# Attention start-up: constant operand rows set by memset, first placement split by heads, PE kept busy, early jobs reordered

A Trainium2 kernel in raw Bass, reviewed for correctness before it was run.

## The reference

~~~python
import numpy as np
import jax
import jax.numpy as jnp
def _softmax(x, axis=-1):
    return jax.nn.softmax(x, axis=axis)
def _gelu(x):
    return jax.nn.gelu(x, approximate=True)
def _silu(x):
    return jax.nn.silu(x)
def _sigmoid(x):
    return jax.nn.sigmoid(x)
def _layernorm(x, axis=-1, eps=1e-05):
    m = jnp.mean(x, axis=axis, keepdims=True)
    v = jnp.var(x, axis=axis, keepdims=True)
    return (x - m) / jnp.sqrt(v + eps)
def _scatter_add(tgt, idx, src, axis=0):
    return tgt.at[idx].add(src)
def _segment_sum(src, seg, n):
    return jax.ops.segment_sum(src, seg, n)
kernel_name = 'mk_sandwich_d1_jaxref_r4_190b6e'
def setup_inputs(seed: int=0):
    np.random.seed(seed)
    _w = jnp.asarray
    def _L0_attn_setup():
        import jax, jax.numpy as jnp
        import numpy as np
        H = 16
        def rotate_half(x):
            x1 = x[..., ::2]
            x2 = x[..., 1::2]
            return jnp.concatenate((-x2, x1), axis=-1)
        def rope_cache(n, hd):
            freqs = 10000.0 ** (-jnp.arange(0, hd, 2, dtype=jnp.float32) / hd)
            angles = jnp.arange(n, dtype=jnp.float32)[:, None] * freqs
            sin = jnp.sin(angles)
            cos = jnp.cos(angles)
            sin = jnp.stack([sin, sin], axis=-1).reshape(n, hd)
            cos = jnp.stack([cos, cos], axis=-1).reshape(n, hd)
            return (sin, cos)
        key = jax.random.key(seed)
        k1, k2, k3 = jax.random.split(key, 3)
        dim, inner = (256, 256)
        x = jax.random.normal(k1, (2, 512, dim), dtype=jnp.float32)
        w_qkv = jax.random.normal(k2, (dim, 3 * inner), dtype=jnp.float32) * dim ** (-0.5)
        w_out = jax.random.normal(k3, (inner, dim), dtype=jnp.float32) * inner ** (-0.5)
        b_out = jnp.zeros((dim,), dtype=jnp.float32)
        return {'x': x, 'w_qkv': w_qkv, 'w_out': w_out, 'b_out': b_out}
    _L0_attn_in = _L0_attn_setup()
    def _L0_ffn_setup():
        import jax, jax.numpy as jnp
        import numpy as np
        TOP_K = 2
        key = jax.random.key(seed)
        ks = jax.random.split(key, 7)
        B, L, D, H, E, S = (2, 512, 256, 128, 16, 512)
        s = lambda fan_in: (1.0 / np.sqrt(fan_in)).astype(np.float32)
        return {'x': jax.random.normal(ks[0], (B, L, D), jnp.float32), 'gate_w': jax.random.normal(ks[1], (E, D), jnp.float32) * s(D), 'w1': jax.random.normal(ks[2], (E, H, D), jnp.float32) * s(D), 'w2': jax.random.normal(ks[3], (E, D, H), jnp.float32) * s(H), 'sfc1': jax.random.normal(ks[4], (S, D), jnp.float32) * s(D), 'sfc2': jax.random.normal(ks[5], (S, D), jnp.float32) * s(D), 'sfc3': jax.random.normal(ks[6], (D, S), jnp.float32) * s(S)}
    _L0_ffn_in = _L0_ffn_setup()
    _d = {'L0_attn_x': _L0_attn_in['x'], 'L0_attn_w_qkv': _L0_attn_in['w_qkv'], 'L0_attn_w_out': _L0_attn_in['w_out'], 'L0_attn_b_out': _L0_attn_in['b_out'], 'L0_ffn_gate_w': _L0_ffn_in['gate_w'], 'L0_ffn_w1': _L0_ffn_in['w1'], 'L0_ffn_w2': _L0_ffn_in['w2'], 'L0_ffn_sfc1': _L0_ffn_in['sfc1'], 'L0_ffn_sfc2': _L0_ffn_in['sfc2'], 'L0_ffn_sfc3': _L0_ffn_in['sfc3']}
    _x0 = _d['L0_attn_x']
    _d['L0_attn_x'] = jax.random.normal(jax.random.fold_in(jax.random.key(seed), 1), (8, 512, 256), dtype=_x0.dtype)
    del _x0
    return _d
def reference(L0_attn_x, L0_attn_w_qkv, L0_attn_w_out, L0_attn_b_out, L0_ffn_gate_w, L0_ffn_w1, L0_ffn_w2, L0_ffn_sfc1, L0_ffn_sfc2, L0_ffn_sfc3):
    def _L0_attn_ref(x, w_qkv, w_out, b_out):
        import jax, jax.numpy as jnp
        import numpy as np
        H = 16
        def rotate_half(x):
            x1 = x[..., ::2]
            x2 = x[..., 1::2]
            return jnp.concatenate((-x2, x1), axis=-1)
        def rope_cache(n, hd):
            freqs = 10000.0 ** (-jnp.arange(0, hd, 2, dtype=jnp.float32) / hd)
            angles = jnp.arange(n, dtype=jnp.float32)[:, None] * freqs
            sin = jnp.sin(angles)
            cos = jnp.cos(angles)
            sin = jnp.stack([sin, sin], axis=-1).reshape(n, hd)
            cos = jnp.stack([cos, cos], axis=-1).reshape(n, hd)
            return (sin, cos)
        b, n, dim = x.shape
        qkv = x @ w_qkv
        q, k, v = jnp.split(qkv, 3, axis=-1)
        heads = lambda t: t.reshape(b, n, H, -1).transpose(0, 2, 1, 3)
        q, k, v = (heads(q), heads(k), heads(v))
        hd = q.shape[-1]
        sin, cos = rope_cache(n, hd)
        q = q * cos + rotate_half(q) * sin
        k = k * cos + rotate_half(k) * sin
        scale = hd ** (-0.5)
        dots = jnp.einsum('bhid,bhjd->bhij', q, k) * scale
        attn = jax.nn.softmax(dots, axis=-1)
        out = jnp.einsum('bhij,bhjd->bhid', attn, v)
        out = out.transpose(0, 2, 1, 3).reshape(b, n, H * hd)
        return out @ w_out + b_out
    def _L0_ffn_ref(x, gate_w, w1, w2, sfc1, sfc2, sfc3):
        import jax, jax.numpy as jnp
        import numpy as np
        TOP_K = 2
        B, L, D = x.shape
        E = gate_w.shape[0]
        shared = jnp.einsum('bls,ds->bld', jax.nn.silu(jnp.einsum('bld,sd->bls', x, sfc1)) * jnp.einsum('bld,sd->bls', x, sfc2), sfc3)
        logits = jnp.einsum('bld,ed->ble', x, gate_w)
        top_w, top_idx = jax.lax.top_k(logits, TOP_K)
        top_w = jax.nn.softmax(top_w, axis=-1)
        xf = x.reshape(-1, D)
        T = xf.shape[0]
        idx = top_idx.reshape(T, TOP_K)
        wk = top_w.reshape(T, TOP_K)
        dispatch = jnp.zeros((T, E), xf.dtype).at[jnp.arange(T)[:, None], idx].add(wk)
        h = jax.nn.silu(jnp.einsum('td,ehd->teh', xf, w1))
        moe = jnp.einsum('teh,te,edh->td', h, dispatch, w2)
        return moe.reshape(B, L, D) + shared
    x = L0_attn_x
    x = x + _layernorm(_L0_attn_ref(_layernorm(x, axis=-1), L0_attn_w_qkv, L0_attn_w_out, L0_attn_b_out), axis=-1)
    x = x + _layernorm(_L0_ffn_ref(_layernorm(x, axis=-1), L0_ffn_gate_w, L0_ffn_w1, L0_ffn_w2, L0_ffn_sfc1, L0_ffn_sfc2, L0_ffn_sfc3), axis=-1)
    return x
_drawn_inputs = setup_inputs
def setup_inputs(seed=0):
    import zlib
    import numpy as np
    out = dict(_drawn_inputs(seed))
    spreads = {'L0_attn_b_out': (0.0, 0.1)}
    factors = {}
    for name, (base, spread) in spreads.items():
        noise = np.random.default_rng([zlib.crc32(name.encode()), seed]).standard_normal(out[name].shape)
        drawn = base * np.exp(spread * noise) if base else spread * noise
        out[name] = jnp.asarray(drawn.astype(out[name].dtype))
    for name, factor in factors.items():
        out[name] = (out[name] * factor).astype(out[name].dtype)
    return out
~~~

## The kernel before

This version passed the check below.

Parts that the change does not touch are left out, as marked.

~~~python
import math
import concourse.bass as bass
from concourse import mybir
from contextlib import ExitStack
B, N, D, H, HD = 8, 512, 256, 16, 16
P = 128
QT = N // P
DC = D // P
GH = 4
ROW = D + 2
PADS = 2 * B * N
NT = B * QT
E, HID = 16, 128
S = 512
SC = S // P
TILES = 2 * NT + E
REGION = NT * P + P
RECORDS = E * REGION + E * P
W1, W2 = 0, E * DC * HID
S1 = W2 + E * D
S2, S3 = S1 + DC * S, S1 + 2 * DC * S
ALL = S3 + SC * D
CHUNKS = ALL // N + 2
NG = H // GH
NGT = B * NG
EPS = 1e-5
# ... lines 27 to 30 left out
ALU = mybir.AluOpType
ACT = mybir.ActivationFunctionType
AX = mybir.AxisListType
def attention(nc, ctx, x_in, w_qkv, cos_in, sin_in, ident_in, turns, rows_in, split, later_weights, X, O_rows, ident, pad,
              banks, held_parts, qk, v_first, halves, norm_parts, ahead):
    def sb(name, shape, dt=F32):
        return ctx.enter_context(nc.sbuf_tensor(name, shape, dt))
    def sem(name):
        return ctx.enter_context(nc.semaphore(name))
    w_hi, w_lo, xt_hi, xt_lo = held_parts
    stats, meanvar, vareps, rstd = norm_parts
    cos = sb("cos", [P, QT, HD])
    sin = sb("sin", [P, QT, HD])
    late = O_rows[:, NT - 4:NT, :].rearrange("p t d -> p (t d)")
    chunk = [sb("chunk", [P, N])[:, :], late[:, 0:N]]
    chunk_hi = [sb("chunk_hi", [P, N], F32R)[:, :], late[:, N:2 * N].bitcast(F32R)]
    one_rows, zero_rows = chunk[0][0:HD, :], chunk_hi[0][0:HD, :].bitcast(F32)
    O = O_rows[:, :, 0:D]
    qk_raw = [sb(f"qk_raw{i}", [P, 2 * D]) for i in range(2)]
    scratch = sb("scratch", [P, QT * D])
    xn = scratch[:, :].rearrange("p (t d) -> p t d", d=D)
    rope_a, rope_b = scratch[:, 0:2 * D], scratch[:, 2 * D:4 * D]
    v_aug = [v_first, sb("v_aug1", [P, QT, H, 2 * HD])]
# ... lines 54 to 66 left out
    rden = sb("rden", [P, N // 32])
    score, ring, av, misc = banks[0], banks[1:3], banks[3], banks[4]
    DOUBLE = NGT * 8 - 14
    def score_of(R):
        return ring[0] if R > DOUBLE and R % 2 else score
    held = sem("held")
    filled, x_first, x_second, x_third, x_rest, w_loaded, tables = (
        sem(x) for x in "filled x_first x_second x_third x_rest w_loaded tables".split())
    w_hi_done, w_split, consts, rows_set, ones_v, stats_done, aggr_done = (
        sem(x) for x in "w_hi_done w_split consts rows_set ones_v stats_done aggr_done".split())
    var_done, rstd_done, xn_done, xt_ps, xth_done, xtl_done = (
        sem(x) for x in "var_done rstd_done xn_done xt_ps xth_done xtl_done".split())
    qk_ps, qk_out, v_ps, v_done, rope_part, rope_part_v, rope_sum, qk_done = (
        sem(x) for x in "qk_ps qk_out v_ps v_done rope_part rope_part_v rope_sum qk_done".split())
    turn_ps, high_done, low_done, nat_ps, max_done, nm_hi, nm_done = (
        sem(x) for x in "turn_ps high_done low_done nat_ps max_done nm_hi nm_done".split())
    mt_ps, mt_done, sc_ps, exp_done, av_ps, av_read, rden_done, on_done, o_done = (
        sem(x) for x in "mt_ps mt_done sc_ps exp_done av_ps av_read rden_done on_done o_done".split())
    chunk_high, chunk_low = (sem(x) for x in "chunk_high chunk_low".split())
    chunk_in, chunk_out = ([sem(f"{x}{i}") for i in range(2)] for x in ("chunk_in", "chunk_out"))
    stored, placed = ([sem(f"{x}{k}") for k in "qk"] for x in ("stored", "placed"))
    max_placed = [sem(f"max_placed{i}") for i in range(2)]
    x_v = x_in.rearrange("b (t p) d -> p (b t) d", p=P)
    w_v = w_qkv.rearrange("(c p) n -> p c n", p=P)
    FIRST_CHUNK = 2
    FILLED_AT = (4, 8, 12, 16)
    chunk_at = lambda G: G - FIRST_CHUNK if 0 <= G - FIRST_CHUNK < CHUNKS else None
    LEAD = 14
    ROUNDS = [(G, r) for G in range(-5, NGT) for r in range(8)]
    TAIL = [(NGT, r) for r in range(4)]
# ... lines 97 to 103 left out
        return (Ga, kt) if 0 <= Ga < NGT else None
    places = [misc[:, :], av[:, :], score[:, 0, :], score[:, 1, :], *(ring[i][:, a, :] for i in range(2) for a in range(2))]
    AHEAD_OF_ROUNDS = [
        ("xt", 0, 0, 0), ("xt", 0, 1, 1), ("qk", 0, 0, 2), ("qk", 0, 1, 3), ("qk", 0, 2, 4), ("qk", 0, 3, 5), ("v", 0, 0, 0), ("v", 0, 1, 1),
        ("turn", 0, 0, 6), ("turn", 0, 1, 7), ("xt", 1, 0, 0), ("xt", 1, 1, 1), ("turn", 1, 0, 4), ("turn", 1, 1, 5),
        ("qk", 1, 0, 2), ("qk", 1, 1, 3), ("qk", 1, 2, 0), ("qk", 1, 3, 1)]
    LAST_AHEAD = (-2, 3)
    FIRST_BY_VECTOR = (1, 2, 3)
    def copied(b, t):
        return b * QT + t + 1 - len(FIRST_BY_VECTOR) * min(b, 1)
    STEADY = {(0, 1): ("v", 4, 0), (0, 5): ("turn", 4, 0), (0, 7): ("turn", 4, 1), (1, 1): ("v", 3, 1), (1, 5): ("xt", 7, 0),
              (1, 7): ("xt", 7, 1), (2, 1): ("turn", 2, 2), (2, 5): ("turn", 2, 3), (2, 7): ("qk", 6, 0), (3, 1): ("qk", 5, 1),
              (3, 5): ("qk", 5, 2), (3, 7): ("qk", 5, 3)}
    def misc_at(G, r):
        if r == (3 if G < 0 or G % NG else 4):
            return ("m", G + 1, 0) if 0 <= G + 1 < NGT else None
# ... lines 120 to 126 left out
    MISC = [(G, r, misc_at(G, r)) for G, r in ROUNDS if misc_at(G, r)]
    MISC_BEFORE = {now[2]: before[2] for before, now in zip(MISC, MISC[1:])}
    def number(Gn, p, t):
        return Gn * 8 + p * 4 + t
    def rope_products(engine, t, raw, a, b, done):
        heads = lambda x: x.rearrange("p (h d) -> p h d", d=HD)
        src = heads(raw)
        c = cos[:, t, :].unsqueeze(1).broadcast_to([P, 2 * H, HD])
        engine.tensor_tensor(heads(a), src, c, ALU.mult).then_inc(done, 1)
        for half in range(2):
            cols = slice(8 * half, 8 * half + 8)
            engine.tensor_tensor(heads(b)[:, :, cols], src[:, :, 1 - half::2],
                                 sin[:, t, cols].unsqueeze(1).broadcast_to([P, 2 * H, 8]), ALU.mult).then_inc(done, 1)
    def wait_placed(engine, J, kind):
        engine.wait_ge(placed[kind], 16 * 6 * (J + 1))
    def operands(G, p):
        return (st[G // 2 % 3][:, G % 2 * 2 + p, :] for st in (q_st, k_st))
    def norm_at(G):
        b = (G + 8) // NG
        return b if G % NG == 0 and 2 <= b < B else None
    def place(engine, J, kind):
        engine.wait_ge(stored[kind], 32 * (J + 1))
        if J >= 3:
            engine.wait_ge(sc_ps, (J - 3) * 32 + 32)
        st = (q_st, k_st)[kind][J % 3]
        for off, part in ((0, 0), (16, 1 - kind), (32, kind)):
            heads = turned[J % 2, kind, part].rearrange("(h a d) n -> a d h n", a=2, d=HD)
            for a in range(2):
                engine.dma_start(st[64 * a + off:64 * a + off + HD, :, :].bitcast(F32), heads[a]).then_inc(placed[kind], 16)
    def sync_engine(sp):
        sp.dma_start(X[:, 0:QT, :], x_v[:, 0:QT, :]).then_inc(x_first, 16)
        sp.dma_start(w_raw[:, :, :], w_v).then_inc(w_loaded, 16)
        sp.dma_start(ident[:, :], ident_in).then_inc(tables, 16)
        sp.dma_start(cos[:, :, :], cos_in.rearrange("(t p) d -> p t d", p=P)).then_inc(tables, 16)
        sp.dma_start(sin[:, :, :], sin_in.rearrange("(t p) d -> p t d", p=P)).then_inc(tables, 16)
        sp.dma_start(X[:, QT:2 * QT, :], x_v[:, QT:2 * QT, :]).then_inc(x_second, 16)
        experts_t, w_out, gate_t, b_out = later_weights
        split_v = split.rearrange("c p a k r -> c k p a r")
        def load_chunk(c):
            if c > 1:
                sp.wait_ge(chunk_out[c % 2], 32 * (c // 2))
            if c < CHUNKS - 2:
                sp.dma_start(chunk[c % 2], experts_t[:, c * N:(c + 1) * N]).then_inc(chunk_in[c % 2], 16)
            elif c == CHUNKS - 2:
                heads = w_out.rearrange("(a g d) f -> g a d f", a=2, d=HD)
                for g in range(GH):
                    sp.dma_start(chunk[c % 2][32 * g:32 * g + 32, :], heads[g]).then_inc(chunk_in[c % 2], 16)
            else:
                sp.dma_start(chunk[c % 2][:, 0:D], gate_t).then_inc(chunk_in[c % 2], 16)
                sp.dma_start(chunk[c % 2][:, D:2 * D], b_out[None, :].broadcast_to([P, D])).then_inc(chunk_in[c % 2], 16)
        def store_chunk(c):
            sp.wait_ge(chunk_low, c + 1)
            for k, src in enumerate((chunk_hi[c % 2].bitcast(F32), chunk[c % 2])):
                sp.dma_start(split_v[c, k], src.rearrange("p (a r) -> p a r", r=P)).then_inc(chunk_out[c % 2], 16)
        def store(J, kind):
            for part, (src, done) in enumerate(((turned_hi, high_done), (turned_lo, low_done))):
                sp.wait_ge(done, J * 2 + kind + 1)
                sp.dma_start(turned[J % 2, kind, part], src[kind][:, :].bitcast(F32)).then_inc(stored[kind], 16)
        def place_maxima(G):
            sp.wait_ge(mt_done, G + 1)
            for a in range(2):
                sp.dma_start(q_st[G // 2 % 3][64 * a + 48:64 * a + 50, G % 2 * 2:G % 2 * 2 + 2, :].bitcast(F32),
                             max_rows[4 * QT * a:4 * QT * (a + 1), :].bitcast(F32)).then_inc(max_placed[G % 2], 16)
        sp.wait_ge(consts, 1)
        for i in range(3):
            for st, rows in ((q_st, zero_rows), (k_st, one_rows)):
                for a in range(2):
                    sp.dma_start(st[i][64 * a + 48:64 * a + 64, :, :].bitcast(F32),
                                 rows.unsqueeze(1).broadcast_to([HD, 4, N])).then_inc(rows_set, 16)
        sp.wait_ge(rows_set, 16 * 12)
        for b in range(2, 5):
            sp.dma_start(X[:, b * QT:(b + 1) * QT, :], x_v[:, b * QT:(b + 1) * QT, :]).then_inc(x_third, 16)
        for kind in range(2):
            store(0, kind)
        place(sp, 0, 0)
        for kind in range(2):
            store(1, kind)
        place(sp, 1, 0)
        wait_placed(sp, 0, 1)
        place(sp, 1, 1)
        for G in range(-1, NGT):
            turn, b = G % NG, (G + NG) // NG
            later = 1 <= b < B
            if turn == 1 and later:
                store(2 * b, 1)
                place(sp, 2 * b, 0)
            if turn == 2 and later:
                store(2 * b + 1, 0)
            if 0 <= G + 1 < NGT:
                place_maxima(G + 1)
            if G == -1:
                for b in range(5, B):
                    sp.dma_start(X[:, b * QT:(b + 1) * QT, :], x_v[:, b * QT:(b + 1) * QT, :]).then_inc(x_rest, 16)
            if turn == 1 and later:
                place(sp, 2 * b, 1)
            if turn == 3 and later:
# ... lines 223 to 229 left out
            if G in FILLED_AT:
                n = E // len(FILLED_AT)
                at = E * REGION + FILLED_AT.index(G) * n * P
                sp.dma_start(rows_in[at:at + n * P, :].rearrange("(s p) d -> p s d", p=P),
                             pad[:, :].unsqueeze(1).broadcast_to([P, n, ROW])).then_inc(filled, 16)
            if turn == 2 and later:
                store(2 * b + 1, 1)
                place(sp, 2 * b + 1, 0)
            if G == NGT - 4:
# ... lines 239 to 242 left out
                sp.wait_ge(av_ps, (B - 1) * NG * QT)
                ahead["sync"](sp)
        sp.wait_ge(filled, 16 * len(FILLED_AT))
    def gpsimd_engine(pool):
        ahead["constants"]()
        nc.gpsimd.memset(pad[:, 0:D + 1], 0.0)
        nc.gpsimd.iota(pad[:, D + 1:ROW].bitcast(U32), pattern=[[0, 1]], base=PADS, channel_multiplier=1)
        nc.gpsimd.memset(zero_rows, 0.0)
        nc.gpsimd.memset(one_rows, 1.0).then_inc(consts, 1)
        for i in range(2):
            last = nc.gpsimd.memset(v_aug[i][:, :, :, :], 1.0)
        last.then_inc(ones_v, 1)
        pool.wait_ge(ones_v, 1)
        def row_scale(b):
            pool.wait_ge(var_done, b + 1)
            if b > 0:
                pool.wait_ge(xn_done, b * QT)
            nc.gpsimd.tensor_tensor(rstd[:, :], vareps[:, :], halves[:, :], ALU.pow).then_inc(rstd_done, 1)
        def rotated(b, t):
# ... lines 262 to 270 left out
        def rope_add(b, t, elsewhere=len(FIRST_BY_VECTOR)):
            n = b * QT + t
            pool.wait_ge(rope_part, (n - elsewhere) * 3 + 3)
            nc.gpsimd.tensor_tensor(qk[b % 2][:, t, :], rope_a, rope_b, ALU.add).then_inc(qk_done, 1)
        def max_split(Gn):
            of_pairs = lambda x: x[:, :, :].rearrange("p t (r a) -> p t r a", a=2)
# ... lines 277 to 283 left out
            nc.gpsimd.tensor_copy(part(0), of_pairs(part_r).bitcast(F32)).then_inc(nm_done, 1)
            nc.gpsimd.tensor_tensor(part(1), maxima, of_pairs(part_r).bitcast(F32), ALU.subtract).then_inc(nm_done, 1)
        def chunk_rest(c):
            pool.wait_ge(chunk_high, c + 1)
            nc.gpsimd.tensor_tensor(chunk[c % 2], chunk[c % 2], chunk_hi[c % 2].bitcast(F32), ALU.subtract).then_inc(chunk_low, 1)
        pool.wait_ge(tables, 48)
        row_scale(0)
        rotated(0, 0)
        rope_add(0, 0, 0)
        row_scale(1)
        for t in range(QT):
            if t == QT - 1:
                max_split(0)
            rotated(1, t)
            rope_add(1, t)
        for G in range(NGT):
            b = (G + 6) // NG
# ... lines 301 to 319 left out
    def scalar_engine(act):
        def a_job(b, what, n, bank=misc):
# ... lines 322 to 329 left out
                    act.wait_ge(qk_done, b * QT + n - 1)
                nc.scalar.copy(qk_raw[n % 2][:, :], bank[:, :]).then_inc(qk_out, 1)
            if what == "v":
                act.wait_ge(v_ps, b * 2 + n + 1)
                if b > 1 and n == 0:
                    act.wait_ge(av_ps, (b - 1) * NG * QT)
                nc.scalar.copy(v_aug[b % 2][:, 2 * n:2 * n + 2, :, 0:HD].rearrange("p t h d -> p (t h) d"),
                               bank[:, :].rearrange("p (h d) -> p h d", d=HD)).then_inc(v_done, 1)
        def turned_high(J, kind, bank=misc):
            act.wait_ge(turn_ps, J * 2 + kind + 1)
            if J > 0:
                act.wait_ge(stored[kind], 32 * J)
            nc.scalar.copy(turned_hi[kind][:, :], bank[:, :]).then_inc(high_done, 1)
        def misc_job(what, Gm, p):
            if what == "turn":
                turned_high(Gm, p)
            elif what == "m":
                act.wait_ge(mt_ps, Gm + 1)
                if Gm > 0:
                    act.wait_ge(max_placed[(Gm - 1) % 2], 32 * ((Gm - 1) // 2 + 1))
                nc.scalar.copy(max_rows[:, :], misc[0:GH * 2 * QT, 0:P]).then_inc(mt_done, 1)
            else:
                a_job(Gm, what, p)
        def operand_done():
            act.wait_ge(v_ps, 2 * B)
            act.wait_ge(o_done, 2 * DC)
        act.wait_ge(w_loaded, 16)
        nc.scalar.copy(w_hi[:, :, :], w_raw[:, :, :]).then_inc(w_hi_done, 1)
        act.wait_ge(ones_v, 1)
        for what, b, n, place_of in AHEAD_OF_ROUNDS[:-1]:
            if what == "turn":
                if (b, n) == (1, 0):
                    place(act, 0, 1)
                turned_high(b, n, places[place_of])
            elif what != "qk" or b > 0 or n not in FIRST_BY_VECTOR:
                a_job(b, what, n, places[place_of])
        for G, r in ROUNDS:
            if G >= 0:
                R = G * 8 + r
# ... lines 369 to 371 left out
                for a in range(2):
                    act.wait_ge(sc_ps, R * 2 + a + 1)
                    nc.scalar.activation(probs[r // 2 % 2][r % 2][:, a, :], score_of(R)[:, a, :], ACT.Exp,
                                         scale=HD ** -0.5).then_inc(exp_done, 1)
            if misc_at(G, r):
                misc_job(*misc_at(G, r))
            if (G, r) == (-1, 3):
                what, b, n, place_of = AHEAD_OF_ROUNDS[-1]
                a_job(b, what, n, places[place_of])
            if r == 4 and chunk_at(G - 1) is not None:
                c = chunk_at(G - 1)
                act.wait_ge(chunk_in[c % 2], 16 * (c // 2 + 1 + (0, 3, 1)[max(c - CHUNKS + 3, 0)]))
                nc.scalar.copy(chunk_hi[c % 2], chunk[c % 2]).then_inc(chunk_high, 1)
            ahead["scalar"](act, G, r, operand_done)
    def vector_engine(dve):
# ... lines 387 to 389 left out
        def norm_aggregate(b):
# ... lines 391 to 395 left out
            nc.vector.tensor_scalar_add(vareps[:, :], meanvar[:, :, 1], EPS).then_inc(var_done, 1)
        def norm_apply(b, t):
            if t == 0:
                dve.wait_ge(rstd_done, b + 1)
# ... lines 400 to 403 left out
            nc.vector.tensor_scalar(xn[:, t, :], X[:, b * QT + t, :], meanvar[:, t, 0:1], rstd[:, t:t + 1],
                                    ALU.subtract, ALU.mult).then_inc(xn_done, 1)
        def xt_low(b, c, bank=misc):
            dve.wait_ge(xth_done, b * DC + c + 1)
# ... lines 408 to 413 left out
        def row_max(Gn, p, t):
# ... lines 415 to 417 left out
            nc.vector.tensor_reduce(negmax[Gn % 2][:, t, 2 * p:2 * p + 2], ring[t % 2][:, :, :], AX.X, ALU.max,
                                    negate=True).then_inc(max_done, 1)
        def turn_values(Gn):
            dve.wait_ge(av_ps, Gn * QT + QT)
# ... lines 422 to 424 left out
            dve.wait_ge(av_read, Gn + 1)
            nc.vector.reciprocal(rden[:, :], turned_av[:, HD::2 * HD]).then_inc(rden_done, 1)
        def normalise(Gn):
            half = Gn % 2
# ... lines 429 to 431 left out
            nc.vector.tensor_tensor(
                o_blocks[:, :, half * HD:(half + 1) * HD],
                turned_av[:, :].rearrange("p (q j) -> p q j", j=2 * HD)[:, :, 0:HD],
                rden[:, :].unsqueeze(2).broadcast_to([P, N // 32, HD]), ALU.mult).then_inc(on_done, 1)
        def turn_back(Gn):
            b, c = Gn // NG, Gn % NG // 2
            dve.wait_ge(on_done, Gn + 1)
            if Gn == NGT - NG + 1:
                dve.wait_ge(chunk_out[1], 32 * (CHUNKS // 2))
            nc.vector.transpose(turned_rows(O, b, c), o_blocks[:, :, :].rearrange("p (a q) j -> p a (q j)", a=2)).then_inc(o_done, 1)
        dve.wait_ge(x_first, 16)
        for t in range(QT):
            norm_stats(0, t)
        norm_aggregate(0)
        dve.wait_ge(w_hi_done, 1)
        nc.vector.tensor_tensor(w_lo[:, :, :], w_raw[:, :, :], w_hi[:, :, :].bitcast(F32),
                                ALU.subtract).then_inc(w_split, 1)
        for t in range(QT):
            norm_apply(0, t)
        for c in range(DC):
            xt_low(0, c, places[c])
        dve.wait_ge(x_second, 16)
        for t in range(QT):
            norm_stats(1, t)
        norm_aggregate(1)
        dve.wait_ge(tables, 48)
        for i, t in enumerate(FIRST_BY_VECTOR):
            dve.wait_ge(qk_ps, t + 1)
# ... lines 460 to 463 left out
            dve.wait_ge(rope_part_v, i * 3 + 3)
            nc.vector.tensor_tensor(qk[0][:, t, :], pa, pb, ALU.add).then_inc(rope_sum, 1)
        dve.wait_ge(rope_sum, len(FIRST_BY_VECTOR))
        dve.wait_ge(qk_done, 1)
# ... lines 468 to 475 left out
        for G, r in ROUNDS + TAIL:
# ... lines 477 to 489 left out
            if norm_at(G) == 2 and r == 0:
                dve.wait_ge(x_third, 16 * 3)
            if norm_at(G) == 5 and r == 0:
                dve.wait_ge(x_rest, 16 * (B - 5))
            if norm_at(G) is not None and r < 4:
                norm_stats(norm_at(G), r)
# ... lines 496 to 501 left out
    def tensor_engine(pe):
        def a_job(b, what, n, bank=misc):
            if what == "xt":
                if n == 0:
                    pe.wait_ge(xn_done, b * QT + QT)
                for t in range(QT):
                    last = nc.tensor.transpose(bank[:, t * P:(t + 1) * P], xn[:, t, n * P:(n + 1) * P], ident[:, :])
# ... lines 509 to 518 left out
            for j, (k, t, c, x, w) in enumerate(terms):
                last = nc.tensor.matmul(bank[:, k * width:(k + 1) * width], x[:, c, t * P:(t + 1) * P], w[:, c, cols],
                                        start=j == 0, stop=j == len(terms) - 1, skip_group_check=True)
            last.then_inc(qk_ps if what == "qk" else v_ps, 1)
        def misc_free(job):
            if job not in MISC_BEFORE:
                pe.wait_ge(qk_out, copied(1, 2))
# ... lines 526 to 529 left out
            elif what == "m":
                pe.wait_ge(mt_done, Gm + 1)
            elif what == "xt":
                pe.wait_ge(xtl_done, Gm * DC + n + 1)
# ... lines 534 to 537 left out
        def turn_job(J, kind, bank=misc):
# ... lines 539 to 543 left out
            last.then_inc(turn_ps, 1)
        def misc_job(job):
            what, Gm, p = job
            misc_free(job)
# ... lines 548 to 552 left out
                                    ident[:, :]).then_inc(mt_ps, 1)
            else:
                a_job(Gm, what, p)
        def natural_scores(Gn, p, t):
            if t == 0:
                for kind in range(2):
                    wait_placed(pe, Gn // 2, kind)
            if number(Gn, p, t) > 1:
                pe.wait_ge(max_done, number(Gn, p, t) - 1)
            elif number(Gn, p, t) == 0:
                pe.wait_ge(low_done, 4)
            q, k = operands(Gn, p)
            half = ring[t % 2]
# ... lines 566 to 570 left out
        def scores(G, p, kt, a):
            R = G * 8 + kt * 2 + p
            if kt == 0 and a == 0:
                pe.wait_ge(max_placed[G % 2], 32 * (G // 2 + 1))
            if R == DOUBLE + 1:
                pe.wait_ge(max_done, NGT * 8 - 1)
            elif R > DOUBLE:
                pe.wait_ge(exp_done, R * 2 - 3 + a)
# ... lines 579 to 583 left out
            rows = slice(64 * a, 64 * a + 64)
            nc.tensor.matmul(score_of(R)[:, a, :], k[rows, kt * P:(kt + 1) * P], q[rows, :], start=True, stop=True).then_inc(sc_ps, 1)
        def attend(G, kt):
            b, g = G // NG, G % NG
# ... lines 588 to 594 left out
            if kt == QT // 2:
                pe.wait_ge(v_done, b * 2 + 2)
            for i in range(GH):
                last = nc.tensor.matmul(av[32 * i:32 * i + 32, :], v_aug[b % 2][:, kt, g * GH + i, :],
                                        probs[kt % 2][i // 2][:, i % 2, :], start=kt == 0, stop=kt == QT - 1)
            last.then_inc(av_ps, 1)
        pe.wait_ge(w_hi_done, 1)
        pe.wait_ge(tables, 48)
        pe.wait_ge(xn_done, QT)
        def job_ahead(what, b, n, place_of):
            if what == "qk" and b == 0 and n == 0:
                pe.wait_ge(w_split, 1)
            if what == "xt" and b == 1:
                pe.wait_ge(v_done, n + 1)
            if what == "turn":
                turn_job(b, n, places[place_of])
            else:
                a_job(b, what, n, places[place_of])
        for job in AHEAD_OF_ROUNDS[:-1]:
            job_ahead(*job)
        for G, r in ROUNDS:
            if 0 <= G < NGT:
                scores(G, r % 2, r // 2, 0)
            if natural_at(G, r):
                natural_scores(*natural_at(G, r))
            if 0 <= G < NGT:
                scores(G, r % 2, r // 2, 1)
            if av_at(G, r):
                attend(*av_at(G, r))
            if misc_at(G, r):
                misc_job(misc_at(G, r))
            if (G, r) == LAST_AHEAD:
                job_ahead(*AHEAD_OF_ROUNDS[-1])
            ahead["tensor"](pe, G, r, lambda: pe.wait_ge(max_done, NGT * 8))
        attend(NGT - 1, QT - 1)
    return sync_engine, gpsimd_engine, scalar_engine, vector_engine, tensor_engine
def run_block(nc, sync=None, gpsimd=None, scalar=None, vector=None, tensor=None):
    with nc.Block() as block:
        if sync:
# ... lines 634 to 640 left out
        if tensor:
            block.tensor(tensor)
def products(nc, out_ap, pieces, first=True, last=True):
    n = 3 * len(pieces)
    terms = [pair for st, mv in pieces for pair in ((st[1], mv[0]), (st[0], mv[1]), (st[0], mv[0]))]
# ... lines 646 to 652 left out
def feed_forward(nc, ctx, iota_in, upper_in, split, rows_in, rows_out, out, X, O_rows, ident, pad, before):
    def sb(name, shape, dt=F32):
        return ctx.enter_context(nc.sbuf_tensor(name, shape, dt))
    def sem(name):
        return ctx.enter_context(nc.semaphore(name))
    def live(b):
        return 0 <= b < B
    O = O_rows[:, :, 0:D]
# ... lines 661 to 668 left out
    with ExitStack() as for_attention:
        qk = [for_attention.enter_context(nc.sbuf_tensor(f"qk{i}", [P, QT, 2 * D], F32)) for i in range(2)]
        v_first = for_attention.enter_context(nc.sbuf_tensor("v_aug0", [P, QT, H, 2 * HD], F32))
    shared = sb("shared", [P, (ALL - S1) // P, 2, P], F32R)
    wide_bank = lambda name: ctx.enter_context(nc.psum_tensor(name, [P, 2, N], F32))
    banks = [wide_bank("scores"), wide_bank("ring0"), wide_bank("ring1")]
    banks += [ctx.enter_context(nc.psum_tensor(x, [P, N], F32)) for x in ("av", "misc")]
# ... lines 676 to 691 left out
    ROWS = [0, 2, 4, 6, 7, 1, 3, 5]
    EARLY = 5
# ... lines 694 to 701 left out
    WO, GW, BIAS = 0, DC * D, DC * D + DC * P
    LAST = B + 1
# ... lines 704 to 708 left out
    RING = {job: n for n, job in enumerate(ring_jobs())}
    RING_AT = ring_jobs()
# ... lines 711 to 716 left out
    def early(m):
        return 0 <= m < EARLY * SC
    def operand_free(engine, b):
        if b == B - 1:
            engine.wait_ge(proj_s, 2 * B)
        else:
            if b > 1:
                engine.wait_ge(gate_s, b - 1)
            if b % 2 == 0 and b > 0:
                engine.wait_ge(g_s, b // 2 * SC)
    def ring_free(pe, job):
        n = RING[job]
        if n < 2:
# ... lines 730 to 770 left out
    def powers(pool, s):
# ... lines 772 to 778 left out
        if s > 0 and live(s):
            pool.wait_ge(x2_s, s * QT)
        nc.gpsimd.tensor_tensor(result[:, lo:hi, :], base[:, lo:hi, :], power[:, lo:hi, :], ALU.pow).then_inc(ratio_s, 1)
    def operand_rows(b):
        return tiles(O, b)
# ... lines 784 to 890 left out
    with ExitStack() as sub:
        sbt = lambda name, shape, dt=F32: sub.enter_context(nc.sbuf_tensor("a_" + name, shape, dt))
# ... lines 893 to 914 left out
        def sync(sp):
            sp.dma_start(upper, upper_in).then_inc(consts_in, 16)
            sp.dma_start(iota[:, :], iota_in).then_inc(consts_in, 16)
            whole = whole_of(experts)
            for b in range(B):
# ... lines 920 to 924 left out
                if b == 0:
                    sp.wait_ge(consts, 3)
                for i in range(2):
                    t = b * QT + 2 * i
                    if b > 0:
                        sp.wait_ge(scattered[i], 32 * b)
                    sp.dma_start(second_rows[i][:, :, 0:D], O[:, t:t + 2, :]).then_inc(copied[i], 16)
                    sp.dma_start(second_rows[i][:, :, D:ROW], extra[:, t:t + 2, :]).then_inc(copied[i], 16)
            sp.wait_ge(counts_s, 1)
            at_r = [sp.alloc_register(name=f"count_at{e}") for e in range(E)]
            sp.load(at_r, counts_i[0:1, :])
            for e in range(E):
                at = sp.snap(at_r[e], min_val=e * REGION, max_val=(e + 1) * REGION - P)
                sp.dma_start(rows_in[bass.ds(at, P), :], pad[:, :]).then_inc(zeroed, 16)
            sp.wait_ge(weights_in, 16 * B)
            sp.wait_ge(counts_s, 2)
# ... lines 941 to 953 left out
        def gpsimd(pool):
            nc.gpsimd.iota(O_rows[:, :, D + 1:ROW].bitcast(U32), pattern=[[P, NT], [0, 1]], base=0, channel_multiplier=1).then_inc(consts, 1)
            nc.gpsimd.iota(extra[:, :, 1:2].bitcast(U32), pattern=[[P, NT], [0, 1]], base=NT * P, channel_multiplier=1).then_inc(consts, 1)
            nc.gpsimd.iota(numbers[:, 0:NT], pattern=[[P, NT]], base=0, channel_multiplier=0)
            nc.gpsimd.iota(numbers[:, NT:NT + 1], pattern=[[0, 1]], base=0, channel_multiplier=1).then_inc(consts, 1)
            pool.wait_ge(consts, 3)
            def scatter(b, i, k):
                if not live(b):
# ... lines 962 to 970 left out
                for j in range(2):
                    t = b * QT + 2 * i + j
                    nc.gpsimd.indirect_dma_start(
                        out=rows_in, out_offset=bass.IndirectOffsetOnAxis(ap=slots_i[:, t, k:k + 1], axis=0),
                        in_=second_rows[i][:, j, :] if k else O_rows[:, t, :], in_offset=None).then_inc((scattered if k else first_rows)[i], 16)
            for s in range(1, LAST + 1):
                if live(s):
# ... lines 978 to 1038 left out
        def vector(dve):
# ... lines 1040 to 1087 left out
            def slot_rows(b):
# ... lines 1089 to 1092 left out
                nc.vector.tensor_tensor(chosen[:, :, :].rearrange("p (t k) e -> p t k e", k=2),
                                        hot[b % 2][:, :, :].rearrange("p (t k) e -> p t k e", k=2),
                                        rank.unsqueeze(2).broadcast_to([P, QT, 2, E]), ALU.mult).then_inc(table_s, 1)
                dve.wait_ge(table_s, 2 * b + 1)
                nc.vector.tensor_reduce(slots[:, :], chosen[:, :, :], AX.X, ALU.add).then_inc(table_s, 1)
# ... lines 1098 to 1105 left out
            def counts():
                dve.wait_ge(total_s, 1)
                after(nc.vector.tensor_copy(total[:, :], ring_of(("total", 0, 0))[:, 0:E]))
                nc.vector.scalar_tensor_tensor(counts_i[:, :], iota[0:1, :], float(REGION), total[0:1, :], ALU.mult, ALU.add).then_inc(counts_s, 1)
            def ends():
                after(nc.vector.tensor_tensor(wide[:, :, :], total[:, :].unsqueeze(2).broadcast_to([P, E, NT]),
# ... lines 1112 to 1118 left out
            def owners():
# ... lines 1120 to 1125 left out
                nc.vector.scalar_tensor_tensor(owner[:, 1:2], step, float(P), passed_sum[:, 1:2], ALU.mult, ALU.add).then_inc(table_s, 1)
            def tables():
                dve.wait_ge(turned_s, 1)
                nc.vector.tensor_copy(tables_i[:, :], ring_of(("turn", 0, 0))[0:2, 0:TILES]).then_inc(counts_s, 1)
            nc.vector.memset(window[0][:, 0, :].bitcast(F32), 0.0).then_inc(summed_s, 1)
            dve.wait_ge(consts, 3)
            nc.vector.tensor_copy(places[:, :], numbers[:, :]).then_inc(set_s, 1)
            dve.wait_ge(set_s, 1)
            for s in range(1, LAST + 1):
# ... lines 1135 to 1171 left out
        def tensor(pe):
# ... lines 1173 to 1226 left out
            for s in range(1, LAST + 1):
# ... lines 1228 to 1230 left out
                if s == LAST:
                    pe.wait_ge(summed_s, 2 * B + 1)
                    ring_free(pe, ("total", 0, 0))
                    nc.tensor.matmul(ring_of(("total", 0, 0))[:, 0:E], ones_r[:, :], window[B % 2][:, 0, :], start=True, stop=True).then_inc(total_s, 1)
                turn(pe, s - 1)
                if s == 1:
# ... lines 1237 to 1254 left out
    with ExitStack() as sub:
        sbt = lambda name, shape, dt=F32: sub.enter_context(nc.sbuf_tensor("m_" + name, shape, dt))
        msem = lambda name: sub.enter_context(nc.semaphore("m_" + name))
        PAIRS = TILES // 2
        LOADS, HELD = 9, 4
# ... lines 1260 to 1285 left out
        X_AHEAD, TURN_LAG, OUT_LAG = 2, 1, 2
        STEPS = range(-X_AHEAD, PAIRS + OUT_LAG)
        M0, M1 = EARLY * SC, B * SC
        NORM_AT = {M0 + q: j for j, q in enumerate((3, 4, 5, 6, 7, 8, 9))}
        ADDED, PLAIN, AHEAD = B - 2, 2, 6
# ... lines 1291 to 1293 left out
        def sends(i):
            return 32 * len(range(i, PAIRS, LOADS))
        def all_sent(engine):
            for i in range(LOADS):
                engine.wait_ge(sent[i], sends(i))
        def sync(sp):
            AT = 16
            at_r = [sp.alloc_register(name=f"row_at{j}") for j in range(AT)]
            for s in range(PAIRS):
# ... lines 1303 to 1306 left out
                for f in range(2 if s >= len(first_loaded) else 0):
                    at = sp.snap(at_r[(2 * s + f) % AT], min_val=0, max_val=RECORDS - P)
                    sp.dma_start(rows[s % LOADS][:, f, :], rows_in[bass.ds(at, P), :]).then_inc(loaded[s % LOADS], 16)
            for b in ROWS[:ADDED]:
                sp.dma_start(out_v[b], tiles(X, b)).then_inc(x_out, 16)
# ... lines 1312 to 1502 left out
        def tensor(pe):
            AT = 16
# ... lines 1505 to 1591 left out
def transformer_layer(nc, x, w_qkv, w_out, b_out, gate_t, experts_t, cos, sin, ident_in, iota,
                      upper, steps, rows128, rows_in, rows_out, out):
    with ExitStack() as ctx:
        X = ctx.enter_context(nc.sbuf_tensor("X", [P, NT, D], F32))
        O_rows = ctx.enter_context(nc.sbuf_tensor("O", [P, NT, ROW], F32))
        pad = ctx.enter_context(nc.sbuf_tensor("pad", [P, ROW], F32))
        ident = ctx.enter_context(nc.sbuf_tensor("identity", [P, P], F32))
        records = nc.dram_tensor("records", (RECORDS, ROW), F32, kind="Internal").ap()
        split = nc.dram_tensor("split", (CHUNKS, P, SC, 2, P), F32, kind="Internal").ap()
# ... lines 1601 to 1608 left out
def kernel(L0_attn_x, L0_attn_w_qkv, L0_attn_w_out, L0_attn_b_out, L0_ffn_gate_w, L0_ffn_w1, L0_ffn_w2,
# ... lines 1610 to 1624 left out
    inputs = {
# ... lines 1626 to 1639 left out
        "rows128": np.tile(np.arange(NT, dtype=np.float32) * P, (P, 1)),
        "iota": np.tile(np.arange(E, dtype=np.float32), (P, 1)),
    }
    nc = bacc.Bacc("TRN2", target_bir_lowering=False, num_devices=1)
    aps = {k: nc.dram_tensor("in_" + k, a.shape, mybir.dt.from_np(a.dtype), kind="ExternalInput").ap()
           for k, a in inputs.items()}
    out = nc.dram_tensor("out", (B, N, D), F32, kind="ExternalOutput").ap()
    rows_in, rows_out = (nc.dram_tensor(name, (TILES * P, D), F32, kind="Internal").ap() for name in ("rows_in", "rows_out"))
# ... lines 1648 to 1651 left out
~~~

## The change

The change shortens the time before the first attention rounds. Memsets of the operand tiles on the Vector and GpSimd engines replace the twelve broadcast DMAs that filled the constant rows of `q_st` and `k_st`. The first operand set is placed in two halves, so that group 0 can start once its own two head slots have landed, and ACT issues the first maxima DMA itself. Zero matmuls keep TensorE active while it waits for data, normalisation of batch 0 goes ahead of the weight split, and the last start-up projection moves in front of the rounds.

~~~diff
--- before.py
+++ after.py
@@ -43,9 +43,8 @@
     sin = sb("sin", [P, QT, HD])
     late = O_rows[:, NT - 4:NT, :].rearrange("p t d -> p (t d)")
     chunk = [sb("chunk", [P, N])[:, :], late[:, 0:N]]
     chunk_hi = [sb("chunk_hi", [P, N], F32R)[:, :], late[:, N:2 * N].bitcast(F32R)]
-    one_rows, zero_rows = chunk[0][0:HD, :], chunk_hi[0][0:HD, :].bitcast(F32)
     O = O_rows[:, :, 0:D]
     qk_raw = [sb(f"qk_raw{i}", [P, 2 * D]) for i in range(2)]
     scratch = sb("scratch", [P, QT * D])
     xn = scratch[:, :].rearrange("p (t d) -> p t d", d=D)
@@ -69,10 +68,10 @@
     DOUBLE = NGT * 8 - 14
     def score_of(R):
         return ring[0] if R > DOUBLE and R % 2 else score
     held = sem("held")
-    filled, x_first, x_second, x_third, x_rest, w_loaded, tables = (
-        sem(x) for x in "filled x_first x_second x_third x_rest w_loaded tables".split())
+    first_rows_set, filled, x_first, x_second, x_third, x_rest, w_loaded, tables = (
+        sem(x) for x in "first_rows_set filled x_first x_second x_third x_rest w_loaded tables".split())
     w_hi_done, w_split, consts, rows_set, ones_v, stats_done, aggr_done = (
         sem(x) for x in "w_hi_done w_split consts rows_set ones_v stats_done aggr_done".split())
     var_done, rstd_done, xn_done, xt_ps, xth_done, xtl_done = (
         sem(x) for x in "var_done rstd_done xn_done xt_ps xth_done xtl_done".split())
@@ -84,8 +83,9 @@
         sem(x) for x in "mt_ps mt_done sc_ps exp_done av_ps av_read rden_done on_done o_done".split())
     chunk_high, chunk_low = (sem(x) for x in "chunk_high chunk_low".split())
     chunk_in, chunk_out = ([sem(f"{x}{i}") for i in range(2)] for x in ("chunk_in", "chunk_out"))
     stored, placed = ([sem(f"{x}{k}") for k in "qk"] for x in ("stored", "placed"))
+    first_placed = [sem(f"first_placed{k}") for k in "qk"]
     max_placed = [sem(f"max_placed{i}") for i in range(2)]
     x_v = x_in.rearrange("b (t p) d -> p (b t) d", p=P)
     w_v = w_qkv.rearrange("(c p) n -> p c n", p=P)
     FIRST_CHUNK = 2
@@ -106,9 +106,8 @@
     AHEAD_OF_ROUNDS = [
         ("xt", 0, 0, 0), ("xt", 0, 1, 1), ("qk", 0, 0, 2), ("qk", 0, 1, 3), ("qk", 0, 2, 4), ("qk", 0, 3, 5), ("v", 0, 0, 0), ("v", 0, 1, 1),
         ("turn", 0, 0, 6), ("turn", 0, 1, 7), ("xt", 1, 0, 0), ("xt", 1, 1, 1), ("turn", 1, 0, 4), ("turn", 1, 1, 5),
         ("qk", 1, 0, 2), ("qk", 1, 1, 3), ("qk", 1, 2, 0), ("qk", 1, 3, 1)]
-    LAST_AHEAD = (-2, 3)
     FIRST_BY_VECTOR = (1, 2, 3)
     def copied(b, t):
         return b * QT + t + 1 - len(FIRST_BY_VECTOR) * min(b, 1)
     STEADY = {(0, 1): ("v", 4, 0), (0, 5): ("turn", 4, 0), (0, 7): ("turn", 4, 1), (1, 1): ("v", 3, 1), (1, 5): ("xt", 7, 0),
@@ -136,24 +135,36 @@
         for half in range(2):
             cols = slice(8 * half, 8 * half + 8)
             engine.tensor_tensor(heads(b)[:, :, cols], src[:, :, 1 - half::2],
                                  sin[:, t, cols].unsqueeze(1).broadcast_to([P, 2 * H, 8]), ALU.mult).then_inc(done, 1)
-    def wait_placed(engine, J, kind):
-        engine.wait_ge(placed[kind], 16 * 6 * (J + 1))
+    def wait_placed(engine, J, kind, half=1):
+        if J or half:
+            engine.wait_ge(placed[kind], 16 * 6 * (J + 1))
+        else:
+            engine.wait_ge(first_placed[kind], 16 * 6)
     def operands(G, p):
         return (st[G // 2 % 3][:, G % 2 * 2 + p, :] for st in (q_st, k_st))
     def norm_at(G):
         b = (G + 8) // NG
         return b if G % NG == 0 and 2 <= b < B else None
-    def place(engine, J, kind):
+    def place(engine, J, kind, of_heads=slice(0, 4), done=None):
         engine.wait_ge(stored[kind], 32 * (J + 1))
-        if J >= 3:
+        if J == 0:
+            engine.wait_ge(first_rows_set, 2)
+        elif J < 3:
+            engine.wait_ge(rows_set, 2 * J)
+        else:
             engine.wait_ge(sc_ps, (J - 3) * 32 + 32)
         st = (q_st, k_st)[kind][J % 3]
         for off, part in ((0, 0), (16, 1 - kind), (32, kind)):
             heads = turned[J % 2, kind, part].rearrange("(h a d) n -> a d h n", a=2, d=HD)
             for a in range(2):
-                engine.dma_start(st[64 * a + off:64 * a + off + HD, :, :].bitcast(F32), heads[a]).then_inc(placed[kind], 16)
+                engine.dma_start(st[64 * a + off:64 * a + off + HD, of_heads, :].bitcast(F32), heads[a][:, of_heads, :]).then_inc((done or placed)[kind], 16)
+    def place_maxima(engine, G):
+        engine.wait_ge(mt_done, G + 1)
+        for a in range(2):
+            engine.dma_start(q_st[G // 2 % 3][64 * a + 48:64 * a + 50, G % 2 * 2:G % 2 * 2 + 2, :].bitcast(F32),
+                             max_rows[4 * QT * a:4 * QT * (a + 1), :].bitcast(F32)).then_inc(max_placed[G % 2], 16)
     def sync_engine(sp):
         sp.dma_start(X[:, 0:QT, :], x_v[:, 0:QT, :]).then_inc(x_first, 16)
         sp.dma_start(w_raw[:, :, :], w_v).then_inc(w_loaded, 16)
         sp.dma_start(ident[:, :], ident_in).then_inc(tables, 16)
@@ -181,29 +192,18 @@
         def store(J, kind):
             for part, (src, done) in enumerate(((turned_hi, high_done), (turned_lo, low_done))):
                 sp.wait_ge(done, J * 2 + kind + 1)
                 sp.dma_start(turned[J % 2, kind, part], src[kind][:, :].bitcast(F32)).then_inc(stored[kind], 16)
-        def place_maxima(G):
-            sp.wait_ge(mt_done, G + 1)
-            for a in range(2):
-                sp.dma_start(q_st[G // 2 % 3][64 * a + 48:64 * a + 50, G % 2 * 2:G % 2 * 2 + 2, :].bitcast(F32),
-                             max_rows[4 * QT * a:4 * QT * (a + 1), :].bitcast(F32)).then_inc(max_placed[G % 2], 16)
-        sp.wait_ge(consts, 1)
-        for i in range(3):
-            for st, rows in ((q_st, zero_rows), (k_st, one_rows)):
-                for a in range(2):
-                    sp.dma_start(st[i][64 * a + 48:64 * a + 64, :, :].bitcast(F32),
-                                 rows.unsqueeze(1).broadcast_to([HD, 4, N])).then_inc(rows_set, 16)
-        sp.wait_ge(rows_set, 16 * 12)
         for b in range(2, 5):
             sp.dma_start(X[:, b * QT:(b + 1) * QT, :], x_v[:, b * QT:(b + 1) * QT, :]).then_inc(x_third, 16)
         for kind in range(2):
             store(0, kind)
-        place(sp, 0, 0)
+        place(sp, 0, 0, slice(0, 2), first_placed)
+        for kind in range(2):
+            place(sp, 0, kind, slice(2, 4))
         for kind in range(2):
             store(1, kind)
         place(sp, 1, 0)
-        wait_placed(sp, 0, 1)
         place(sp, 1, 1)
         for G in range(-1, NGT):
             turn, b = G % NG, (G + NG) // NG
             later = 1 <= b < B
@@ -211,10 +211,10 @@
                 store(2 * b, 1)
                 place(sp, 2 * b, 0)
             if turn == 2 and later:
                 store(2 * b + 1, 0)
-            if 0 <= G + 1 < NGT:
-                place_maxima(G + 1)
+            if 0 < G + 1 < NGT:
+                place_maxima(sp, G + 1)
             if G == -1:
                 for b in range(5, B):
                     sp.dma_start(X[:, b * QT:(b + 1) * QT, :], x_v[:, b * QT:(b + 1) * QT, :]).then_inc(x_rest, 16)
             if turn == 1 and later:
@@ -245,15 +245,14 @@
         sp.wait_ge(filled, 16 * len(FILLED_AT))
     def gpsimd_engine(pool):
         ahead["constants"]()
         nc.gpsimd.memset(pad[:, 0:D + 1], 0.0)
-        nc.gpsimd.iota(pad[:, D + 1:ROW].bitcast(U32), pattern=[[0, 1]], base=PADS, channel_multiplier=1)
-        nc.gpsimd.memset(zero_rows, 0.0)
-        nc.gpsimd.memset(one_rows, 1.0).then_inc(consts, 1)
-        for i in range(2):
-            last = nc.gpsimd.memset(v_aug[i][:, :, :, :], 1.0)
-        last.then_inc(ones_v, 1)
-        pool.wait_ge(ones_v, 1)
+        nc.gpsimd.iota(pad[:, D + 1:ROW].bitcast(U32), pattern=[[0, 1]], base=PADS, channel_multiplier=1).then_inc(consts, 1)
+        nc.gpsimd.memset(v_aug[0][:, :, :, :], 1.0).then_inc(ones_v, 1)
+        def constant_rows(i):
+            nc.gpsimd.memset(q_st[i][:, :, :].bitcast(F32), 0.0).then_inc(rows_set, 1)
+            nc.gpsimd.memset(k_st[i][:, :, :].bitcast(F32), 1.0).then_inc(rows_set, 1)
+        constant_rows(1)
         def row_scale(b):
             pool.wait_ge(var_done, b + 1)
             if b > 0:
                 pool.wait_ge(xn_done, b * QT)
@@ -286,12 +285,16 @@
         def chunk_rest(c):
             pool.wait_ge(chunk_high, c + 1)
             nc.gpsimd.tensor_tensor(chunk[c % 2], chunk[c % 2], chunk_hi[c % 2].bitcast(F32), ALU.subtract).then_inc(chunk_low, 1)
         pool.wait_ge(tables, 48)
+        pool.wait_ge(consts, 1)
         row_scale(0)
         rotated(0, 0)
         rope_add(0, 0, 0)
         row_scale(1)
+        pool.wait_ge(xn_done, 2 * QT)
+        constant_rows(2)
+        nc.gpsimd.memset(v_aug[1][:, :, :, :], 1.0).then_inc(ones_v, 1)
         for t in range(QT):
             if t == QT - 1:
                 max_split(0)
             rotated(1, t)
@@ -332,8 +335,10 @@
             if what == "v":
                 act.wait_ge(v_ps, b * 2 + n + 1)
                 if b > 1 and n == 0:
                     act.wait_ge(av_ps, (b - 1) * NG * QT)
+                if b == 1 and n == 0:
+                    act.wait_ge(ones_v, 2)
                 nc.scalar.copy(v_aug[b % 2][:, 2 * n:2 * n + 2, :, 0:HD].rearrange("p t h d -> p (t h) d"),
                                bank[:, :].rearrange("p (h d) -> p h d", d=HD)).then_inc(v_done, 1)
         def turned_high(J, kind, bank=misc):
             act.wait_ge(turn_ps, J * 2 + kind + 1)
@@ -358,9 +363,9 @@
         act.wait_ge(ones_v, 1)
         for what, b, n, place_of in AHEAD_OF_ROUNDS[:-1]:
             if what == "turn":
                 if (b, n) == (1, 0):
-                    place(act, 0, 1)
+                    place(act, 0, 1, slice(0, 2), first_placed)
                 turned_high(b, n, places[place_of])
             elif what != "qk" or b > 0 or n not in FIRST_BY_VECTOR:
                 a_job(b, what, n, places[place_of])
         for G, r in ROUNDS:
@@ -374,8 +379,10 @@
                     nc.scalar.activation(probs[r // 2 % 2][r % 2][:, a, :], score_of(R)[:, a, :], ACT.Exp,
                                          scale=HD ** -0.5).then_inc(exp_done, 1)
             if misc_at(G, r):
                 misc_job(*misc_at(G, r))
+                if misc_at(G, r) == ("m", 0, 0):
+                    place_maxima(act, 0)
             if (G, r) == (-1, 3):
                 what, b, n, place_of = AHEAD_OF_ROUNDS[-1]
                 a_job(b, what, n, places[place_of])
             if r == 4 and chunk_at(G - 1) is not None:
@@ -438,17 +445,19 @@
             dve.wait_ge(on_done, Gn + 1)
             if Gn == NGT - NG + 1:
                 dve.wait_ge(chunk_out[1], 32 * (CHUNKS // 2))
             nc.vector.transpose(turned_rows(O, b, c), o_blocks[:, :, :].rearrange("p (a q) j -> p a (q j)", a=2)).then_inc(o_done, 1)
+        nc.vector.memset(q_st[0][:, :, :].bitcast(F32), 0.0).then_inc(first_rows_set, 1)
+        nc.vector.memset(k_st[0][:, :, :].bitcast(F32), 1.0).then_inc(first_rows_set, 1)
         dve.wait_ge(x_first, 16)
         for t in range(QT):
             norm_stats(0, t)
         norm_aggregate(0)
+        for t in range(QT):
+            norm_apply(0, t)
         dve.wait_ge(w_hi_done, 1)
         nc.vector.tensor_tensor(w_lo[:, :, :], w_raw[:, :, :], w_hi[:, :, :].bitcast(F32),
                                 ALU.subtract).then_inc(w_split, 1)
-        for t in range(QT):
-            norm_apply(0, t)
         for c in range(DC):
             xt_low(0, c, places[c])
         dve.wait_ge(x_second, 16)
         for t in range(QT):
@@ -555,9 +564,9 @@
                 a_job(Gm, what, p)
         def natural_scores(Gn, p, t):
             if t == 0:
                 for kind in range(2):
-                    wait_placed(pe, Gn // 2, kind)
+                    wait_placed(pe, Gn // 2, kind, Gn % 2)
             if number(Gn, p, t) > 1:
                 pe.wait_ge(max_done, number(Gn, p, t) - 1)
             elif number(Gn, p, t) == 0:
                 pe.wait_ge(low_done, 4)
@@ -597,8 +606,13 @@
             for i in range(GH):
                 last = nc.tensor.matmul(av[32 * i:32 * i + 32, :], v_aug[b % 2][:, kt, g * GH + i, :],
                                         probs[kt % 2][i // 2][:, i % 2, :], start=kt == 0, stop=kt == QT - 1)
             last.then_inc(av_ps, 1)
+        def keep_awake(times):
+            for _ in range(times):
+                nc.tensor.matmul(places[7][:, 0:D], pad[:, 0:P], pad[:, 0:D], start=True, stop=True)
+        pe.wait_ge(consts, 1)
+        keep_awake(12)
         pe.wait_ge(w_hi_done, 1)
         pe.wait_ge(tables, 48)
         pe.wait_ge(xn_done, QT)
         def job_ahead(what, b, n, place_of):
@@ -609,10 +623,12 @@
             if what == "turn":
                 turn_job(b, n, places[place_of])
             else:
                 a_job(b, what, n, places[place_of])
-        for job in AHEAD_OF_ROUNDS[:-1]:
+        for i, job in enumerate(AHEAD_OF_ROUNDS):
             job_ahead(*job)
+            if i == DC - 1:
+                keep_awake(4)
         for G, r in ROUNDS:
             if 0 <= G < NGT:
                 scores(G, r % 2, r // 2, 0)
             if natural_at(G, r):
@@ -622,10 +638,8 @@
             if av_at(G, r):
                 attend(*av_at(G, r))
             if misc_at(G, r):
                 misc_job(misc_at(G, r))
-            if (G, r) == LAST_AHEAD:
-                job_ahead(*AHEAD_OF_ROUNDS[-1])
             ahead["tensor"](pe, G, r, lambda: pe.wait_ge(max_done, NGT * 8))
         attend(NGT - 1, QT - 1)
     return sync_engine, gpsimd_engine, scalar_engine, vector_engine, tensor_engine
 def run_block(nc, sync=None, gpsimd=None, scalar=None, vector=None, tensor=None):
~~~

## The check

The check is the build for the chip, then a run in the instruction-level simulator with its race detector on. The run must end, and the outputs must be finite and agree with the reference within bounds. The ways it can end:

A. it passes
B. a data race: two accesses to the same memory (SBUF, PSUM or DRAM) that nothing orders, a PSUM bank conflict among them
C. a semaphore race: a wait that different increments can meet, or an increment or clear that is not ordered with a wait and can change what the wait sees
D. deadlock or hang: instructions wait on each other for ever, whether the build finds the cycle, the simulator stops, or the run times out
E. NaN or inf turns up in an output or on the way
F. wrong values: finite, but they differ from the reference by more than the check allows
G. a read of memory that was never written or still holds another tile's data, or an access out of bounds
H. the build refuses the kernel: no space, an operand or instruction that the hardware rules do not allow, or a check of the builder such as low-precision accumulation
I. the chip stops the program with an error

## The review, before the run

**Constant rows.** The old DMAs wrote partitions 48–63 and 112–127 of each tile. The new memsets cover all of `q_st[i]` (0.0) and `k_st[i]` (1.0). `place` then overwrites partitions 0–47 and 64–111, so the final contents are the same.
- Tile 0 is set by DVE, which increments `first_rows_set` twice. Both issuers, SP and ACT, wait for 2 inside `place`.
- Tiles 1 and 2 are set by Pool, and `rows_set` reaches 2, then 4. The waits are `2 * J` for J = 1 and 2.
- J ≥ 3 keeps the `sc_ps` wait.
- Another full-partition tile sharing these bytes would already have lost its data to the old row DMAs, so hidden aliasing is unlikely.
- The F32 view of an F32R tile under memset has a precedent in `window[0]`.

**Split placement.** Each call issues 3 parts × 2 halves = 6 DMAs, or 96.
- `first_placed[0]` is filled by SP only and `first_placed[1]` by ACT only.
- `placed[k]` gets 96 from head slots 2–3 of J = 0, then 96 per J, so `16 * 6 * (J + 1)` still holds.
- Group 0 reads slots 0–1 and waits on `first_placed`. Group 1 reads slots 2–3 and waits on `placed`.
- `wait_placed(sp, 0, 1)` is gone. It ordered an ACT placement before an SP one on the same semaphore. The visible `placed` increments now all come from SP, which is how kind 0 worked in the passing version.

**DRAM `turned`.** `store(2, kind)` overwrites what the J = 0 placements read. It needs `high_done` from the turn of J = 2, which `STEADY` appears to put at G = 0, r = 5 and 7. With `LEAD = 14`, group 1's natural scores start near round −6. PE has therefore waited for both halves before that turn.

**Maxima.** ACT issues G = 0 after its own `mt_done`, having already passed `first_rows_set`. SP's G = 2 adds to the same `max_placed[0]`, but it needs `mt_done >= 3`. ACT reaches that only after its Gm = 1 job waited for `max_placed[0] >= 32`. The two issuers are ordered.

**`pad` and `consts`.** SP no longer waits on `consts` before its filler DMAs read `pad`. The order survives: `pad` is written on Pool before `ones_v`, ACT waits `ones_v`, ACT increments `high_done`, and SP waits for it. PE and Pool wait `consts` directly. That also orders the constants that `row_scale` reads.

**Zero matmuls.** They read `pad[:, 0:256]`, inside the memset `0:D + 1`. They write `places[7]`, one bank of `ring[1]`, with start and stop both set. The next writer of that bank is PE's own turn (0, 1), and nobody reads the bank before it.

**`v_aug[1]`.** Pool now fills it late. ACT waits `ones_v >= 2` before job v(1, 0), and v(1, 1) follows on the same engine. PE learns of the ones through `v_done`.

**Deadlock.** Pool waits `xn_done >= 8` after `row_scale(1)`. From Pool, DVE waits only for `rstd_done >= 2` and the first `qk_done`, both already issued. `norm_apply(0)` needs `row_scale(0)`, which does not depend on the weight split. PE still waits `w_split` before the first qk job.

**Moved job qk(1, 3).** It writes `av`, last used by xt(1, 1). The qk jobs of batch 1 before it need the same xt results. ACT still copies it at (−1, 3), ahead of the first `attend`.

**X loads.** `x_third` lost only waits on the constant rows. `x_rest` lost the wait on `mt_done`, but still follows `high_done` and `low_done` of 4, hence every read of the raw weights.

**Least trust.** The unseen definitions around `w_raw`, and the unseen waits in `a_job` and `norm_apply`, deserve the least. An ordering that leaned on `xn_done` implying the weight split, or on a removed SP wait, would become a race. Every early writer found comes after `w_split` or on a separate tile.

Chances: A 0.83, B 0.05, C 0.03, D 0.03, E 0.005, F 0.015, G 0.02, H 0.015, I 0.005.

Forecast: A

## The result

The version passed the check. It also gave the right result on a Trainium2 chip.

## Which parts matter

Each of these was run through the same check:

- the change without its part at lines 290 to 362 (from `row_scale(0)`) of the kernel before: failed with a data race ("RaceCondition: Single-core race (core 0) / READ(halves) without proper synchronization with prior op WRITE(halves) which is Pool instruction #5, but this READ is only synchronized with Pool instructions through #4. / Prior Instruction I-685 :  PL Memset out=[dt.float32@halves_set:[[4, 128], [1, 4]]] mode=Const constant=3204448256 ")

## Why

The passing run settles the result. One run with a part left out shows which wait carries the start of Pool. The other places below rest on reading the code.

**`halves` and `row_scale(0)`: decided by a run.** The kernel before had `pool.wait_ge(ones_v, 1)` ahead of everything Pool did next, so it also covered the constants set at the start of Pool. The change deletes that line and puts `pool.wait_ge(consts, 1)` before `row_scale(0)`. The increment sits on the `iota` of `pad`, after `ahead["constants"]()` in Pool's program.

Without the part at lines 290 to 362, the check reports a read of `halves` that "is only synchronized with Pool instructions through #4", while the memset that wrote it is "Pool instruction #5". The memset constant 3204448256 is the bit pattern of -0.5, the exponent that `ALU.pow` reads. Writer and reader are both Pool, and program order alone did not satisfy the check. That part also holds other edits, which that failure does not isolate.

**Constant rows.** DVE sets tile 0 and `place` waits `first_rows_set >= 2`. Pool sets tile 1 (count 2) and tile 2 (count 4), against `engine.wait_ge(rows_set, 2 * J)`. The memsets cover whole tiles, so a placement that went too early would be overwritten with 0.0 or 1.0. Leaving out one of these waits was not run.

**Two issuers of J = 0.** Each half of a kind is 6 DMAs, 96 in count. Head slots 0 and 1 (two heads each) go to `first_placed`, with SP alone for kind 0 and ACT alone for kind 1. Head slots 2 and 3 go to `placed`, from SP. The old line `wait_placed(sp, 0, 1)` kept ACT's and SP's increments of `placed[1]` apart. If all halves had used `placed` without that line, a wait of 96 could have been met by a mixture. Not run.

**Maxima.** ACT places G = 0, and SP's guard became `0 < G + 1 < NGT`. Had it stayed `0 <=`, `max_placed[0]` would have received an extra 32, and later waits on it could have passed one placement early. Not run.

**`v_aug[1]`.** Pool now fills it late. `act.wait_ge(ones_v, 2)` stands before ACT's first copy into it. With nothing to order the two, the memset could land on copied values. Not run alone.

**Reordered weight split.** `norm_apply(0, t)` now runs before `w_lo` is written. PE still has `pe.wait_ge(w_split, 1)` before the first qk job, so `xn_done` need not imply the split.

**Moved job and zero matmuls.** qk(1, 3) writes `av`, which ACT copies at (-1, 3). The first `attend` needs `probs`, which ACT writes later in its own order. `keep_awake` writes `places[7]`, half of `ring[1]`, whose next writer is PE's own turn (0, 1). Its operand lies inside `pad[:, 0:D + 1]`, and `pe.wait_ge(consts, 1)` orders it.

**Not settled.** The waits in the lines left out of `a_job`, `attend` and `norm_apply` cannot be read here. No run shows whether `pool.wait_ge(xn_done, 2 * QT)` is needed for correctness; no hazard that it guards is visible. No timing is given, so the gain is unknown.

## On a chip

The version gave the right result on a Trainium2 chip; with `wait_placed(sp, 0, 1)` gone, the J = 1 placements and the upper half of J = 0 both come from SP on the same `placed[1]`. The Trainium skill's page "DMA: Bandwidth & Descriptors" reports that early engine completions of a later DMA can fill a count before an earlier one has landed. In the code SP's waits between the two are on `high_done`, `low_done`, `stored` and `rows_set`, and the `stored` count needs stores that SP issued after the first on the same engines: by that page each engine's increment lands after its earlier writes, so the first has landed.

## The review in hindsight

The forecast was right. The step that a run bears out is the one on `consts`, which replaces what the deleted `ones_v` wait had also covered, though the review does not name that deletion: "PE and Pool wait `consts` directly. That also orders the constants that `row_scale` reads." The run with that part left out fails on exactly this, the read of `halves`.

The counts for `first_placed`, `placed`, `rows_set` and `max_placed` were worked out with numbers, and each new semaphore was tied to its issuer.

One step was thinner. The removal of `wait_placed(sp, 0, 1)` was closed with "which is how kind 0 worked in the passing version". That precedent is good evidence for the check, since kind 0 already had both placements come from SP on one semaphore. It does not count J = 1's increments against the wait of 96. The `xn_done >= 8` wait was examined only for deadlock; what it protects, if anything, was not asked.

## What to carry to other kernels

When a wait is deleted because its named purpose has moved, list everything issued before the matching increment: a later reader may have relied on it. Here a wait named for `v_aug` also ordered `halves`, and the check rejected the version without the part that holds the replacement wait, even though writer and reader sit on the same engine. When DMAs from more than one placement share a semaphore, count every increment that can be in flight against each wait; the Trainium skill's DMA page advises one semaphore per slot in flight.
